# Reassignment of PSUM banks across the interaction sums and the first two top layers, with added Tensor-engine waits in the first layer

A Trainium2 kernel in raw Bass, reviewed for correctness before it was run.

## The reference

~~~python
import numpy as np
import jax
import jax.numpy as jnp
def _softmax(x, axis=-1):
    return jax.nn.softmax(x, axis=axis)
def _gelu(x):
    return jax.nn.gelu(x, approximate=True)
def _silu(x):
    return jax.nn.silu(x)
def _sigmoid(x):
    return jax.nn.sigmoid(x)
def _layernorm(x, axis=-1, eps=1e-05):
    m = jnp.mean(x, axis=axis, keepdims=True)
    v = jnp.var(x, axis=axis, keepdims=True)
    return (x - m) / jnp.sqrt(v + eps)
def _scatter_add(tgt, idx, src, axis=0):
    return tgt.at[idx].add(src)
def _segment_sum(src, seg, n):
    return jax.ops.segment_sum(src, seg, n)
kernel_name = 'mk_dlrm_tower_d1_rec_r8_32f0d0'
def setup_inputs(seed: int=0):
    np.random.seed(seed)
    _w = jnp.asarray
    def _rec_inputs():
        import jax
        import jax.numpy as jnp
        _tk = jax.random.key(seed)
        dense_ctx = jax.random.normal(jax.random.fold_in(_tk, 190), (512, 16), jnp.float32)
        ids = jnp.stack([jax.random.randint(jax.random.fold_in(_tk, 200 + f), (512,), 0, v, jnp.int32) for f, v in enumerate([1250, 1250, 1000, 1000, 1000, 12500, 12500, 1250, 12500, 1000, 1000, 125000, 125000, 1250, 12500, 12500, 12500, 1000, 125000, 125000, 125000, 12500, 12500, 1000, 125000, 12500])], axis=1)
        tbl_0 = 0.05 * jax.random.normal(jax.random.fold_in(_tk, 500 + 0), (1250, 32), jnp.float32)
        tbl_1 = 0.05 * jax.random.normal(jax.random.fold_in(_tk, 500 + 1), (1250, 32), jnp.float32)
        tbl_2 = 0.05 * jax.random.normal(jax.random.fold_in(_tk, 500 + 2), (1000, 32), jnp.float32)
        tbl_3 = 0.05 * jax.random.normal(jax.random.fold_in(_tk, 500 + 3), (1000, 32), jnp.float32)
        tbl_4 = 0.05 * jax.random.normal(jax.random.fold_in(_tk, 500 + 4), (1000, 32), jnp.float32)
        tbl_5 = 0.05 * jax.random.normal(jax.random.fold_in(_tk, 500 + 5), (12500, 32), jnp.float32)
        tbl_6 = 0.05 * jax.random.normal(jax.random.fold_in(_tk, 500 + 6), (12500, 32), jnp.float32)
        tbl_7 = 0.05 * jax.random.normal(jax.random.fold_in(_tk, 500 + 7), (1250, 32), jnp.float32)
        tbl_8 = 0.05 * jax.random.normal(jax.random.fold_in(_tk, 500 + 8), (12500, 32), jnp.float32)
        tbl_9 = 0.05 * jax.random.normal(jax.random.fold_in(_tk, 500 + 9), (1000, 32), jnp.float32)
        tbl_10 = 0.05 * jax.random.normal(jax.random.fold_in(_tk, 500 + 10), (1000, 32), jnp.float32)
        tbl_11 = 0.05 * jax.random.normal(jax.random.fold_in(_tk, 500 + 11), (125000, 32), jnp.float32)
        tbl_12 = 0.05 * jax.random.normal(jax.random.fold_in(_tk, 500 + 12), (125000, 32), jnp.float32)
        tbl_13 = 0.05 * jax.random.normal(jax.random.fold_in(_tk, 500 + 13), (1250, 32), jnp.float32)
        tbl_14 = 0.05 * jax.random.normal(jax.random.fold_in(_tk, 500 + 14), (12500, 32), jnp.float32)
        tbl_15 = 0.05 * jax.random.normal(jax.random.fold_in(_tk, 500 + 15), (12500, 32), jnp.float32)
        tbl_16 = 0.05 * jax.random.normal(jax.random.fold_in(_tk, 500 + 16), (12500, 32), jnp.float32)
        tbl_17 = 0.05 * jax.random.normal(jax.random.fold_in(_tk, 500 + 17), (1000, 32), jnp.float32)
        tbl_18 = 0.05 * jax.random.normal(jax.random.fold_in(_tk, 500 + 18), (125000, 32), jnp.float32)
        tbl_19 = 0.05 * jax.random.normal(jax.random.fold_in(_tk, 500 + 19), (125000, 32), jnp.float32)
        tbl_20 = 0.05 * jax.random.normal(jax.random.fold_in(_tk, 500 + 20), (125000, 32), jnp.float32)
        tbl_21 = 0.05 * jax.random.normal(jax.random.fold_in(_tk, 500 + 21), (12500, 32), jnp.float32)
        tbl_22 = 0.05 * jax.random.normal(jax.random.fold_in(_tk, 500 + 22), (12500, 32), jnp.float32)
        tbl_23 = 0.05 * jax.random.normal(jax.random.fold_in(_tk, 500 + 23), (1000, 32), jnp.float32)
        tbl_24 = 0.05 * jax.random.normal(jax.random.fold_in(_tk, 500 + 24), (125000, 32), jnp.float32)
        tbl_25 = 0.05 * jax.random.normal(jax.random.fold_in(_tk, 500 + 25), (12500, 32), jnp.float32)
        _rk = jax.random.fold_in(_tk, 7)
        W_top1 = 0.0606339 * jax.random.normal(jax.random.fold_in(_tk, 801), (272, 512), jnp.float32)
        W_top2 = 0.0441942 * jax.random.normal(jax.random.fold_in(_tk, 802), (512, 256), jnp.float32)
        W_top3 = 0.0625 * jax.random.normal(jax.random.fold_in(_tk, 803), (256, 1), jnp.float32)
        b_top1 = jnp.zeros((512,), jnp.float32)
        b_top2 = jnp.zeros((256,), jnp.float32)
        return (dense_ctx, ids, tbl_0, tbl_1, tbl_2, tbl_3, tbl_4, tbl_5, tbl_6, tbl_7, tbl_8, tbl_9, tbl_10, tbl_11, tbl_12, tbl_13, tbl_14, tbl_15, tbl_16, tbl_17, tbl_18, tbl_19, tbl_20, tbl_21, tbl_22, tbl_23, tbl_24, tbl_25, W_top1, b_top1, W_top2, b_top2, W_top3)
    dense_ctx, ids, tbl_0, tbl_1, tbl_2, tbl_3, tbl_4, tbl_5, tbl_6, tbl_7, tbl_8, tbl_9, tbl_10, tbl_11, tbl_12, tbl_13, tbl_14, tbl_15, tbl_16, tbl_17, tbl_18, tbl_19, tbl_20, tbl_21, tbl_22, tbl_23, tbl_24, tbl_25, W_top1, b_top1, W_top2, b_top2, W_top3 = _rec_inputs()
    def _L0_rec_setup():
        import jax, jax.numpy as jnp
        import numpy as np
        M_FIELDS = 26
        H1 = 128
        H2 = 128
        BATCH = 256
        EMB_K = 32
        def _cin_layer(x_prev, x0, W, b):
            return jnp.einsum('bik,bjk,hij->bhk', x_prev, x0, W) + b[None, :, None]
        key = jax.random.key(seed)
        k0, k1, k2, k3, k4 = jax.random.split(key, 5)
        inputs = jax.random.normal(k0, (BATCH, M_FIELDS, EMB_K), dtype=jnp.float32)
        W1 = jax.random.normal(k1, (H1, M_FIELDS, M_FIELDS), dtype=jnp.float32) * 0.05
        b1 = jax.random.normal(k2, (H1,), dtype=jnp.float32) * 0.05
        W2 = jax.random.normal(k3, (H2, H1, M_FIELDS), dtype=jnp.float32) * 0.05
        b2 = jax.random.normal(k4, (H2,), dtype=jnp.float32) * 0.05
        return {'inputs': inputs, 'W1': W1, 'b1': b1, 'W2': W2, 'b2': b2}
    _L0_rec_all = _L0_rec_setup()
    _L0_rec_in = {k: v for k, v in _L0_rec_all.items() if k in ('W1', 'b1', 'W2', 'b2')}
    del _L0_rec_all
    return {'dense_ctx': dense_ctx, 'ids': ids, 'tbl_0': tbl_0, 'tbl_1': tbl_1, 'tbl_2': tbl_2, 'tbl_3': tbl_3, 'tbl_4': tbl_4, 'tbl_5': tbl_5, 'tbl_6': tbl_6, 'tbl_7': tbl_7, 'tbl_8': tbl_8, 'tbl_9': tbl_9, 'tbl_10': tbl_10, 'tbl_11': tbl_11, 'tbl_12': tbl_12, 'tbl_13': tbl_13, 'tbl_14': tbl_14, 'tbl_15': tbl_15, 'tbl_16': tbl_16, 'tbl_17': tbl_17, 'tbl_18': tbl_18, 'tbl_19': tbl_19, 'tbl_20': tbl_20, 'tbl_21': tbl_21, 'tbl_22': tbl_22, 'tbl_23': tbl_23, 'tbl_24': tbl_24, 'tbl_25': tbl_25, 'W_top1': W_top1, 'b_top1': b_top1, 'W_top2': W_top2, 'b_top2': b_top2, 'W_top3': W_top3, 'L0_rec_W1': _L0_rec_in['W1'], 'L0_rec_b1': _L0_rec_in['b1'], 'L0_rec_W2': _L0_rec_in['W2'], 'L0_rec_b2': _L0_rec_in['b2']}
def reference(dense_ctx, ids, tbl_0, tbl_1, tbl_2, tbl_3, tbl_4, tbl_5, tbl_6, tbl_7, tbl_8, tbl_9, tbl_10, tbl_11, tbl_12, tbl_13, tbl_14, tbl_15, tbl_16, tbl_17, tbl_18, tbl_19, tbl_20, tbl_21, tbl_22, tbl_23, tbl_24, tbl_25, W_top1, b_top1, W_top2, b_top2, W_top3, L0_rec_W1, L0_rec_b1, L0_rec_W2, L0_rec_b2):
    import jax
    import jax.numpy as jnp
    def _L0_rec_ref(inputs, W1, b1, W2, b2):
        import jax, jax.numpy as jnp
        import numpy as np
        M_FIELDS = 26
        H1 = 128
        H2 = 128
        BATCH = 256
        EMB_K = 32
        def _cin_layer(x_prev, x0, W, b):
            return jnp.einsum('bik,bjk,hij->bhk', x_prev, x0, W) + b[None, :, None]
        x1 = _cin_layer(inputs, inputs, W1, b1)
        x2 = _cin_layer(x1, inputs, W2, b2)
        res = jnp.concatenate([x1, x2], axis=1)
        return jnp.sum(res, axis=-1)
    e = jnp.stack([tbl_0[ids[:, 0]], tbl_1[ids[:, 1]], tbl_2[ids[:, 2]], tbl_3[ids[:, 3]], tbl_4[ids[:, 4]], tbl_5[ids[:, 5]], tbl_6[ids[:, 6]], tbl_7[ids[:, 7]], tbl_8[ids[:, 8]], tbl_9[ids[:, 9]], tbl_10[ids[:, 10]], tbl_11[ids[:, 11]], tbl_12[ids[:, 12]], tbl_13[ids[:, 13]], tbl_14[ids[:, 14]], tbl_15[ids[:, 15]], tbl_16[ids[:, 16]], tbl_17[ids[:, 17]], tbl_18[ids[:, 18]], tbl_19[ids[:, 19]], tbl_20[ids[:, 20]], tbl_21[ids[:, 21]], tbl_22[ids[:, 22]], tbl_23[ids[:, 23]], tbl_24[ids[:, 24]], tbl_25[ids[:, 25]]], axis=1)
    z = _L0_rec_ref(e, L0_rec_W1, L0_rec_b1, L0_rec_W2, L0_rec_b2)
    z = z.reshape(z.shape[0], -1)
    h = jnp.concatenate([z, dense_ctx], axis=1)
    h = jnp.maximum(h @ W_top1 + b_top1, 0.0)
    h = jnp.maximum(h @ W_top2 + b_top2, 0.0)
    y = h @ W_top3
    return y
_drawn_inputs = setup_inputs
def setup_inputs(seed=0):
    import zlib
    import numpy as np
    out = dict(_drawn_inputs(seed))
    spreads = {'b_top1': (0.0, 0.8), 'b_top2': (0.0, 0.8)}
    factors = {'tbl_0': 8.0,
     'tbl_1': 8.0,
     'tbl_2': 8.0,
     'tbl_3': 8.0,
     'tbl_4': 8.0,
     'tbl_5': 8.0,
     'tbl_6': 8.0,
     'tbl_7': 8.0,
     'tbl_8': 8.0,
     'tbl_9': 8.0,
     'tbl_10': 8.0,
     'tbl_11': 8.0,
     'tbl_12': 8.0,
     'tbl_13': 8.0,
     'tbl_14': 8.0,
     'tbl_15': 8.0,
     'tbl_16': 8.0,
     'tbl_17': 8.0,
     'tbl_18': 8.0,
     'tbl_19': 8.0,
     'tbl_20': 8.0,
     'tbl_21': 7.526,
     'tbl_22': 8.0,
     'tbl_23': 8.0,
     'tbl_24': 8.0,
     'tbl_25': 8.0,
     'L0_rec_W1': 8.0,
     'L0_rec_W2': 3.983,
     'dense_ctx': 6.003}
    for name, (base, spread) in spreads.items():
        noise = np.random.default_rng([zlib.crc32(name.encode()), seed]).standard_normal(out[name].shape)
        drawn = base * np.exp(spread * noise) if base else spread * noise
        out[name] = jnp.asarray(drawn.astype(out[name].dtype))
    for name, factor in factors.items():
        out[name] = (out[name] * factor).astype(out[name].dtype)
    return out
~~~

## The kernel before

This version failed with a data race:

~~~text
PsumBankConflict: PSUM bank conflict (core 0): Activation READ(z_ps) and the earlier PE WRITE(z_ps) both use PSUM bank 4, partitions 0-31, and nothing orders them: the earlier instruction is PE instruction #198 and engine Activation is only synchronized with PE instructions through #193. Two engines may not access one 2048-byte PSUM bank within the same 32-partition quadrant at the same time, reads included and whether or not their bytes overlap (here partitions 0-127 on PE and 0-127 on Activation): the bank is one single-ported RAM per partition and the hardware does not arbitrate. On trn2 the NEFF runs to completion and NRT reports TRAINIUM_NC_ERROR_TYPE_PSUM_COLLISION (NRT_EXEC_COMPLETED_WITH_ERR, code 1004), a colliding read can return corrupted data and a colliding Activation or DVE write is mostly dropped; measured for every pairing of a PE write, an Activation read or write and a DVE read or write in one block, clean across quadrants and across banks. Order the two with a semaphore wait, or put them on different banks. (neuron-cc's scheduler fences such pairs, in a pass concourse does not run; Tile serializes the accesses to each PSUM bank.)
Prior Instruction I-1697 :  PE Matmult out=[dt.float32@z_ps_set:[[512, 128], [1, 128]]] in=[dt.float32@across_set+256:[[384, 109], [1, 128]], dt.float32@room_w_set+4864:[[4992, 109], [1, 128]]] start_tensor_calc=False stop_tensor_calc=True tile_size=(128, 128) tile_position=(0, 0)  update:S[s_z1_ps]++1
[cut]
~~~

~~~python
from contextlib import ExitStack
import concourse.bass as bass
from concourse import mybir
F32 = mybir.dt.float32
I32 = mybir.dt.int32
ALU = mybir.AluOpType
ACT = mybir.ActivationFunctionType
P = 128
QUARTERS = 4
ROWS = P // QUARTERS
def tri(j):
    return j * (j + 1) // 2
def dlrm_tower(nc, dense, ids, tables, W_top1, b_top1, W_top2, b_top2, W_top3, W1, b1, W2, b2, out):
    BATCH, ND = dense.shape
    NF = ids.shape[1]
    K = tables[0].shape[1]
    H = W1.shape[0]
    H1, H2 = W_top2.shape
    BLOCKS = BATCH // P
    assert H == P and K == P // QUARTERS and BATCH % P == 0 and H1 % P == 0 and H2 % P == 0
    M1, M2 = H1 // P, H2 // P
    HALF = NF // 2
    assert NF == 2 * HALF and tri(HALF) + 1 <= 96
    NP = tri(HALF)
    ALONE = 96
    ROWS_OF = [ALONE, ALONE + HALF]
    NCH = 2
    NL = NF + 1
    WIDE = NL * QUARTERS
    PER = 4
    GROUPS = ROWS // PER
    NG = NCH * GROUPS
    RING = 4
    assert PER * WIDE <= 512 and NG % RING == 0
    SHORT, SPLIT, MOVED, HOST = 7, 7, 8, 9
    assert tri(SHORT) <= 32 < tri(SPLIT + 1) <= 64 and tri(MOVED + 1) <= 64 and tri(HOST + 1) <= 64
    MOVES = 5
    N_OWN = HALF - HOST
    PER_CHUNK = N_OWN + HALF
    Z1 = NCH * PER_CHUNK
    N_CROSS = (HALF - 1) // QUARTERS
    assert N_CROSS * QUARTERS == HALF - 1
    N_SLOTS = Z1 + 2 + N_CROSS
    def own(c, l):
        return c * PER_CHUNK + l - HOST
    def cross(c, m):
        return c * PER_CHUNK + N_OWN + m
    STAY = [(own(c, l), c, HALF * c + l, tri(l + 1)) for c in range(NCH) for l in range(HOST + 1, HALF)] + \
           [(cross(c, m), c, HALF * (1 - c) + m, NP + 1) for c in range(NCH) for m in range(SPLIT + 2, HALF)]
    MOVE = [(cross(c, m), c, HALF * (1 - c) + m, k) for c in range(NCH)
            for m, k in [(m, ALONE + tri(SHORT)) for m in range(SHORT)] +
            [(SPLIT, P), (SPLIT + 1, ALONE + tri(SPLIT + 1) - 32)]] + \
           [(own(c, HOST), c, HALF * c + HOST, 64 + tri(MOVED + 1)) for c in range(NCH)]
    EARLY = 6
    FIRST = 5
    SPREAD_AT = [12, 13, 14, 15, 22, 23, 24, 25]
    PARTS = [0, HALF, NF]
    CUTS = [0, HALF, NF - 3, NF]
    NCUT = len(CUTS) - 1
    SAME = HALF * (HALF + 1)
    FW = SAME + HALF * HALF + 1
    with ExitStack() as ctx:
        def sb(name, shape, dt=F32):
            return ctx.enter_context(nc.sbuf_tensor(name, shape, dt))
        def bank(name):
            return ctx.enter_context(nc.psum_tensor(name, [P, 512], F32))
        def sem(name):
            return ctx.enter_context(nc.semaphore(name))
        idx = sb("idx", [P, BLOCKS, NF], I32)
        idx_now = sb("idx_now", [P, NF], I32)
        emb = sb("emb", [P, NF, K])
        embT = sb("embT", [P, ROWS, NF])
        diag = sb("diag", [P, ROWS, NF + 1, QUARTERS])
        pairs = [sb(f"pairs{c}", [P, ROWS, ROWS_OF[c]]) for c in range(NCH)]
        room_t = sb("room_t", [P, NCH, NL, P])
        T = [room_t[:, c, :, :] for c in range(NCH)]
        w2t = room_t[:, :, :, :].rearrange("p c l h -> p (c l) h")[:, 0:NF, :]
        across = sb("across", [P, N_CROSS, P])
        w1_nat = sb("w1_nat", [P, NF, NF])
        w1f = sb("w1f", [P, FW])
        F = sb("F", [P, NF, FW])
        same = F[:, :, 0:SAME].rearrange("p c (r s) -> p c r s", s=HALF + 1)
        mixed = F[:, :, SAME:FW - 1].rearrange("p c (b a) -> p c b a", a=HALF)
        room_w = sb("room_w", [P, max(N_SLOTS * P, H * NF)])
        w2_nat = room_w[:, 0:H * NF].rearrange("p (i l) -> p i l", l=NF)
        w12 = room_w[:, 0:N_SLOTS * P].rearrange("p (s h) -> p s h", h=P)
        w12t = sb("w12t", [P, N_SLOTS, P])
        zero = sb("zero", [P, 1])
        one = sb("one", [P, 1])
        top1 = sb("top1", [P, 2, H1])
        top1d = sb("top1d", [ND + 1, H1])
        top2 = sb("top2", [P, M1, H2])
        top3 = sb("top3", [P, M2])
        b2_sb = sb("b2_sb", [P, 1])
        kb2 = sb("kb2", [P, 1])
        bt2 = sb("bt2", [P, M2])
        dense_nat = sb("dense_nat", [P, BLOCKS, ND + 1])
        denseT = sb("denseT", [ND + 1, BLOCKS, P])
        ident = sb("ident", [P, P])
        z = sb("z", [P, 2, P])
        h1 = sb("h1", [P, M1, P])
        h2 = sb("h2", [P, M2, P])
        y = sb("y", [1, P])
        ring = [bank(f"ring{n}") for n in range(RING)]
        z_ps = bank("z_ps")
        h1_ps = bank("h1_ps")
        h2_ps = bank("h2_ps")
        turn_ps = [h1_ps, h2_ps, z_ps, bank("turn_ps")]
        y_ps = h2_ps[0:1, M2 * P:(M2 + 1) * P]
        s_ids = sem("s_ids")
        s_w1 = sem("s_w1")
        s_w2 = sem("s_w2")
        s_dense = sem("s_dense")
        s_top = sem("s_top")
        s_ident0 = sem("s_ident0")
        s_ident = sem("s_ident")
        s_idx = sem("s_idx")
        s_emb = [sem(f"s_emb{f}") for f in range(NF)]
        s_room = sem("s_room")
        s_set = sem("s_set")
        s_clear = sem("s_clear")
        s_w1f0 = sem("s_w1f0")
        s_w1f = sem("s_w1f")
        s_turned = sem("s_turned")
        s_pairs = sem("s_pairs")
        s_fold = sem("s_fold")
        s_packed = sem("s_packed")
        s_w12t = sem("s_w12t")
        s_kb2 = sem("s_kb2")
        s_diag = sem("s_diag")
        s_dT_ps = sem("s_dT_ps")
        s_dT = sem("s_dT")
        s_w2t_ps = sem("s_w2t_ps")
        s_w2t = sem("s_w2t")
        s_F_ps = sem("s_F_ps")
        s_F = sem("s_F")
        s_w12_ps = sem("s_w12_ps")
        s_w12 = [sem("s_w12_act"), sem("s_w12_dve")]
        s_T_ps = sem("s_T_ps")
        s_T = sem("s_T")
        s_z2_ps = sem("s_z2_ps")
        s_z1_ps = sem("s_z1_ps")
        s_z2 = sem("s_z2")
        s_z1 = sem("s_z1")
        s_h1_ps = sem("s_h1_ps")
        s_h1 = sem("s_h1")
        s_h2_ps = sem("s_h2_ps")
        s_h2 = sem("s_h2")
        s_y_ps = sem("s_y_ps")
        s_y = sem("s_y")
        s_out = sem("s_out")
        W12_BATCHES = [range(n, min(n + 4, N_SLOTS)) for n in range(0, N_SLOTS, 4)]
        W2_BATCHES = [range(n, min(n + 4, NF)) for n in range(0, NF, 4)]
        NTOP = 7
        block = ctx.enter_context(nc.Block())
        @block.sync
        def _(sp):
            sp.dma_start(idx[:, :, :], ids.rearrange("(q p) f -> p q f", p=P)).then_inc(s_ids, 16)
            sp.dma_start(room_w[0:P // 2, 0:H * NF], W2.rearrange("h i l -> h (i l)")[0:P // 2, :]).then_inc(s_w2, 16)
            sp.dma_start(w1_nat[:, :, :], W1).then_inc(s_w1, 16)
            sp.dma_start(w1f[:, FW - 1:FW], b1.rearrange("(p o) -> p o", o=1)).then_inc(s_w1, 16)
            sp.dma_start(dense_nat[:, :, 0:ND], dense.rearrange("(q p) d -> p q d", p=P)).then_inc(s_dense, 16)
            sp.dma_start(top1[:, :, :], W_top1[0:2 * P, :].rearrange("(c p) n -> p c n", p=P)).then_inc(s_top, 16)
            sp.dma_start(top1d[0:ND, :], W_top1[2 * P:2 * P + ND, :]).then_inc(s_top, 16)
            sp.dma_start(top1d[ND:ND + 1, :], b_top1.rearrange("(o n) -> o n", o=1)).then_inc(s_top, 16)
            sp.dma_start(top2[:, :, :], W_top2.rearrange("(c p) n -> p c n", p=P)).then_inc(s_top, 16)
            sp.dma_start(b2_sb[:, :], b2.rearrange("(p o) -> p o", o=1)).then_inc(s_top, 16)
            with nc.allow_non_contiguous_dma(reason="a few hundred words"):
                sp.dma_start(bt2[:, :], b_top2.rearrange("(c p) -> p c", p=P)).then_inc(s_top, 16)
                sp.dma_start(top3[:, :], W_top3.rearrange("(c p) o -> p (c o)", p=P)).then_inc(s_top, 16)
            with nc.sync.Fori(0, BLOCKS) as b:
                sp.wait_ge(s_y, b + 1)
                sp.dma_start(out[bass.ds(b * P, P), :].rearrange("p o -> o p"), y[:, :]).then_inc(s_out, 16)
            sp.wait_ge(s_out, 16 * BLOCKS)
        @block.gpsimd
        def _(pool):
            nc.gpsimd.memset(ident[:, :], 0.0).then_inc(s_ident0, 1)
            pool.wait_ge(s_ident0, 1)
            nc.gpsimd.affine_select(out=ident[:, :], in_=ident[:, :], compare_op=ALU.not_equal, fill=1.0, base=0,
                                    pattern=[[-1, P]], channel_multiplier=1).then_inc(s_ident, 1)
            def gathers(b, later):
                for part in range(len(PARTS) - 1):
                    pool.wait_ge(s_idx, b * (len(PARTS) - 1) + part + 1)
                    if later:
                        pool.sem_inc(s_room, 1)
                    for f in range(PARTS[part], PARTS[part + 1]):
                        nc.gpsimd.indirect_dma_start(emb[:, f, :], None, tables[f],
                                                     bass.IndirectOffsetOnAxis(ap=idx_now[:, f:f + 1], axis=0)
                                                     ).then_inc(s_emb[f], 16)
            gathers(0, False)
            with nc.gpsimd.Fori(1, BLOCKS) as b:
                gathers(b, True)
        @block.scalar
        def _(act):
            act.dma_start(room_w[P // 2:P, 0:H * NF], W2.rearrange("h i l -> h (i l)")[P // 2:P, :]).then_inc(s_w2, 16)
            act.wait_ge(s_set, 1)
            nc.scalar.copy(diag[:, :, :, :].rearrange("p r l q -> p (r l q)"),
                           zero[:, 0:1].to_broadcast([P, ROWS * NL * QUARTERS])).then_inc(s_clear, 1)
            act.wait_ge(s_clear, 1)
            for q in range(QUARTERS):
                last = nc.scalar.copy(diag[q * ROWS:(q + 1) * ROWS, :, NF, q],
                                      one[q * ROWS:(q + 1) * ROWS, 0:1].to_broadcast([ROWS, ROWS]))
            last.then_inc(s_clear, 1)
            act.wait_ge(s_dT_ps, 1)
            nc.scalar.copy(denseT[:, :, :].rearrange("p b (r q) -> p b q r", q=QUARTERS),
                           h1_ps[0:ND + 1, :].rearrange("p (b q r) -> p b q r", b=BLOCKS, q=QUARTERS)).then_inc(s_dT, 1)
            def keep_w2t(n):
                batch = W2_BATCHES[n]
                act.wait_ge(s_w2t_ps, n + 1)
                nc.scalar.copy(w2t[:, batch[0]:batch[-1] + 1, :], turn_ps[n % 2 + 1][:, 0:len(batch) * P].rearrange(
                    "p (l h) -> p l h", h=P)).then_inc(s_w2t, 1)
            def spread(b, part, q):
                f0, f1 = CUTS[part], CUTS[part + 1]
                quarter = slice(q * ROWS, (q + 1) * ROWS)
                if q == 0:
                    act.wait_ge(s_turned, NF * b + f1)
                last = nc.scalar.copy(diag[quarter, :, f0:f1, q], embT[quarter, :, f0:f1])
                if q == QUARTERS - 1:
                    last.then_inc(s_diag, 1)
            keep_w2t(0)
            keep_w2t(1)
            for c in range(NF):
                act.wait_ge(s_F_ps, c + 1)
                nc.scalar.copy(F[:, c, :], ring[c % RING][:, 0:FW]).then_inc(s_F, 1)
                if c % 4 == 3 and c // 4 + 2 < len(W2_BATCHES):
                    keep_w2t(c // 4 + 2)
                if c in SPREAD_AT:
                    part, q = divmod(SPREAD_AT.index(c), QUARTERS)
                    spread(0, part, q)
            for part in range(len(SPREAD_AT) // QUARTERS, NCUT):
                for q in range(QUARTERS):
                    spread(0, part, q)
            act.wait_ge(s_top, 16 * NTOP)
            nc.scalar.mul(kb2[:, :], b2_sb[:, :], float(K)).then_inc(s_kb2, 1)
            def keep_T(b, first, end):
                for n in range(first, end):
                    c, g = divmod(n, GROUPS)
                    act.wait_ge(s_T_ps, NG * b + n + 1)
                    rows = ROWS_OF[c]
                    src = ring[n % RING][0:rows, 0:PER * WIDE].rearrange("p (r l q) -> p l r q", r=PER, q=QUARTERS)
                    dst = T[c][0:rows, :, g * PER * QUARTERS:(g + 1) * PER * QUARTERS].rearrange(
                        "p l (r q) -> p l r q", q=QUARTERS)
                    nc.scalar.copy(dst, src).then_inc(s_T, 1)
            def keep_z(b):
                act.wait_ge(s_z2_ps, b + 1)
                nc.scalar.activation(z[:, 1, :], z_ps[:, P:2 * P], ACT.Identity, bias=kb2[:, 0:1]).then_inc(s_z2, 1)
                act.wait_ge(s_z1_ps, b + 1)
                nc.scalar.copy(z[:, 0, :], z_ps[:, 0:P]).then_inc(s_z1, 1)
            def relu1(b):
                for m in range(M1):
                    act.wait_ge(s_h1_ps, M1 * b + m + 1)
                    nc.scalar.activation(h1[:, m, :], h1_ps[:, m * P:(m + 1) * P], ACT.Relu).then_inc(s_h1, 1)
            def relu2(b):
                for m in range(M2):
                    act.wait_ge(s_h2_ps, M2 * b + m + 1)
                    nc.scalar.activation(h2[:, m, :], h2_ps[:, m * P:(m + 1) * P], ACT.Relu,
                                         bias=bt2[:, m:m + 1]).then_inc(s_h2, 1)
            def keep_y(b, later=True):
                act.wait_ge(s_y_ps, b + 1)
                if later:
                    act.wait_ge(s_out, 16 * b)
                nc.scalar.copy(y[:, :].rearrange("p (q r) -> p r q", q=QUARTERS),
                               y_ps.rearrange("p (r q) -> p r q", q=QUARTERS)).then_inc(s_y, 1)
            keep_T(0, 0, NG)
            for n in range(0, len(W12_BATCHES), 2):
                slots = W12_BATCHES[n]
                act.wait_ge(s_w12_ps, n + 1)
                nc.scalar.copy(w12[:, slots[0]:slots[-1] + 1, :], turn_ps[n % 4][:, 0:len(slots) * P].rearrange(
                    "p (s h) -> p s h", h=P)).then_inc(s_w12[0], 1)
            act.wait_ge(s_kb2, 1)
            def tail_of(b, later=True):
                for part in range(NCUT):
                    for q in range(QUARTERS):
                        spread(b + 1, part, q)
                keep_z(b)
                keep_T(b + 1, 0, GROUPS)
                relu1(b)
                keep_T(b + 1, GROUPS, GROUPS + GROUPS // 2)
                relu2(b)
                keep_T(b + 1, GROUPS + GROUPS // 2, NG)
                keep_y(b, later)
            tail_of(0, False)
            with nc.scalar.Fori(1, BLOCKS - 1) as b:
                tail_of(b)
            keep_z(BLOCKS - 1)
            relu1(BLOCKS - 1)
            relu2(BLOCKS - 1)
            keep_y(BLOCKS - 1)
        @block.vector
        def _(dve):
            nc.vector.memset(zero[:, :], 0.0)
            nc.vector.memset(one[:, :], 1.0).then_inc(s_set, 1)
            dve.wait_ge(s_ids, 16)
            for part in range(len(PARTS) - 1):
                fields = slice(PARTS[part], PARTS[part + 1])
                nc.vector.tensor_copy(idx_now[:, fields], idx[:, 0, fields]).then_inc(s_idx, 1)
            nc.vector.memset(dense_nat[:, :, ND:ND + 1], 1.0)
            nc.vector.memset(across[:, :, :], 0.0)
            for c in range(NCH):
                nc.vector.memset(pairs[c][:, :, NP:NP + 1], 1.0)
                nc.vector.memset(pairs[c][:, :, NP + 1:ALONE], 0.0)
            nc.vector.memset(w12t[:, :, :], 0.0).then_inc(s_set, 1)
            def turn(b, f, last_block):
                dve.wait_ge(s_emb[f], 16 * (b + 1))
                nc.vector.transpose(embT[:, :, f], emb[:, f, :]).then_inc(s_turned, 1)
                if f + 1 in PARTS and not last_block:
                    fields = slice(PARTS[PARTS.index(f + 1) - 1], f + 1)
                    ids_next = idx[:, bass.ds(b + 1, 1), fields].rearrange("p o f -> p (o f)") if not isinstance(b, int) else idx[:, b + 1, fields]
                    nc.vector.tensor_copy(idx_now[:, fields], ids_next).then_inc(s_idx, 1)
            def multiply(b, f):
                c, j = divmod(f, HALF)
                f0 = HALF * c
                dve.wait_ge(s_turned, NF * b + f + 1)
                last = nc.vector.tensor_tensor(pairs[c][:, :, tri(j):tri(j + 1)], embT[:, :, f0:f + 1],
                                               embT[:, :, f:f + 1].to_broadcast([P, ROWS, j + 1]), ALU.mult)
                if j == HALF - 1:
                    last.then_inc(s_pairs, 1)
            def products(b, c, later, first=0, end=HALF, last_block=False):
                if later and c == 0:
                    dve.wait_ge(s_pairs, NCH * b)
                for j in range(first, end + (end == HALF)):
                    f = HALF * c + j
                    if j < HALF:
                        if later and f in CUTS:
                            dve.wait_ge(s_diag, NCUT * (b - 1) + 1 + CUTS.index(f))
                        turn(b, f, last_block)
                    if j == 0:
                        if later:
                            dve.wait_ge(s_T_ps, NG * b - NG + GROUPS * (c + 1))
                        if c == 1:
                            nc.vector.tensor_copy(pairs[1][:, :, ALONE:ALONE + HALF], embT[:, :, 0:HALF])
                    else:
                        multiply(b, f - 1)
            def pack(b):
                def move(c):
                    own_l, cross_l = HALF * c, HALF * (1 - c)
                    nc.vector.tensor_copy(T[c][ALONE:ALONE + tri(SHORT), cross_l:cross_l + SHORT, :],
                                          T[c][0:tri(SHORT), own_l:own_l + SHORT, :])
                    nc.vector.tensor_copy(T[c][ALONE:P, cross_l + SPLIT, :], T[c][0:32, own_l + SPLIT, :])
                    left = tri(SPLIT + 1) - 32
                    return nc.vector.tensor_copy(T[c][ALONE:ALONE + left, cross_l + SPLIT + 1, :],
                                                 T[c][32:32 + left, own_l + SPLIT, :])
                def move_to_host(c):
                    return nc.vector.tensor_copy(T[c][64:64 + tri(MOVED + 1), HALF * c + HOST, :],
                                                 T[c][0:tri(MOVED + 1), HALF * c + MOVED, :])
                dve.wait_ge(s_T, NG * b + GROUPS)
                move(0).then_inc(s_packed, 1)
                move_to_host(0).then_inc(s_packed, 1)
                dve.wait_ge(s_T, NG * b + NG)
                alone = T[1][ALONE:ALONE + HALF, HALF:NF, :]
                for q in range(QUARTERS):
                    nc.vector.tensor_copy(across[q * ROWS:q * ROWS + HALF, :, :], alone[:, q * N_CROSS:(q + 1) * N_CROSS, :])
                nc.vector.tensor_copy(T[0][ALONE:ALONE + HALF, NF, :], alone[:, HALF - 1, :]).then_inc(s_packed, 1)
                move(1).then_inc(s_packed, 1)
                dve.wait_ge(s_packed, MOVES * b + 3)
                move_to_host(1).then_inc(s_packed, 1)
            def own_rows(c, l0, l1, j, n):
                at = tri(j)
                if l1 <= SHORT:
                    return [(w12t[:, cross(c, l0):cross(c, l1), ALONE + at:ALONE + at + n], 0, n)]
                if l0 == SPLIT:
                    low = max(0, min(n, 32 - at))
                    return [(w12t[:, cross(c, l0 + k):cross(c, l0 + k) + 1, ALONE + at + i0 - 32 * k:ALONE + at + i1 - 32 * k],
                             i0, i1) for k, i0, i1 in ((0, 0, low), (1, low, n)) if i0 < i1]
                if l0 == MOVED:
                    return [(w12t[:, own(c, HOST):own(c, HOST) + 1, 64 + at:64 + at + n], 0, n)]
                return [(w12t[:, own(c, l0):own(c, l1), at:at + n], 0, n)]
            def ranges(l0):
                ends = ((0, SHORT), (SPLIT, MOVED), (MOVED, HOST), (HOST, HALF))
                return [(max(a, l0), b) for a, b in ends if max(a, l0) < b]
            def F_own(c, w, a, b):
                w = slice(HALF * c + w.start, HALF * c + w.stop) if isinstance(w, slice) else HALF * c + w
                if c == 0:
                    return same[:, w, a, b]
                return same[:, w, b, slice(a.start + 1, a.stop + 1) if isinstance(a, slice) else a + 1]
            def join_own(c, step):
                swap = "p i l -> p l i"
                for j in range(HALF):
                    if step == 0:
                        for l0, l1 in [r for r in ranges(j) if r[0] == j]:
                            for rows, i0, i1 in own_rows(c, j, j + 1, j, j + 1):
                                last = nc.vector.tensor_copy(rows[:, 0, :], F_own(c, j, j, slice(i0, i1)))
                        for l0, l1 in ranges(j + 1):
                            for rows, i0, i1 in own_rows(c, l0, l1, j, j + 1):
                                second = F_own(c, j, slice(l0, l1), slice(i0, i1))
                                last = nc.vector.tensor_tensor(rows, F_own(c, slice(l0, l1), j, slice(i0, i1)),
                                                               second if c == 0 else second.rearrange(swap), ALU.add)
                    elif j > 0:
                        for l0, l1 in ranges(j):
                            for rows, i0, i1 in own_rows(c, l0, l1, j, j):
                                third = F_own(c, slice(i0, i1), slice(l0, l1), j)
                                last = nc.vector.tensor_tensor(rows, rows, third.rearrange(swap), ALU.add)
                return last
            def join_cross(c, step):
                swap = "p i l -> p l i"
                for j in range(HALF):
                    rows = w12t[:, cross(c, 0):cross(c, HALF), tri(j):tri(j) + j + 1]
                    if step == 0 and c == 0:
                        last = nc.vector.tensor_tensor(rows, same[:, HALF:NF, j, 0:j + 1], mixed[:, j, :, 0:j + 1], ALU.add)
                    elif step == 0:
                        last = nc.vector.tensor_tensor(rows, same[:, 0:HALF, 0:j + 1, j + 1],
                                                       mixed[:, HALF + j, 0:j + 1, :].rearrange(swap), ALU.add)
                    elif j > 0:
                        third = mixed[:, 0:j, :, j] if c == 0 else mixed[:, HALF:HALF + j, j, :]
                        rows = rows[:, :, 0:j]
                        last = nc.vector.tensor_tensor(rows, rows, third.rearrange(swap), ALU.add)
                if step == 0:
                    other = slice(HALF * (1 - c), HALF * (2 - c))
                    last = nc.vector.tensor_copy(w12t[:, cross(c, 0):cross(c, HALF), NP:NP + 1], F[:, other, FW - 1:FW])
                return last
            products(0, 0, False, 0, FIRST)
            dve.wait_ge(s_w1, 32)
            w1_same = w1f[:, 0:SAME].rearrange("p (r s) -> p r s", s=HALF + 1)
            w1_mixed = w1f[:, SAME:FW - 1].rearrange("p (b a) -> p b a", a=HALF)
            turned = w1_nat[:, :, :].rearrange("p a b -> p b a")
            flat = w1_nat[:, :, :].rearrange("p a b -> p (a b)")
            nc.vector.tensor_tensor(w1_mixed, w1_nat[:, HALF:NF, 0:HALF], turned[:, HALF:NF, 0:HALF], ALU.add)
            nc.vector.tensor_tensor(w1_same[:, :, 0:HALF], w1_nat[:, 0:HALF, 0:HALF], turned[:, 0:HALF, 0:HALF],
                                    ALU.add).then_inc(s_w1f0, 1)
            dve.wait_ge(s_w1f0, 1)
            for r in range(HALF):
                b_r = HALF + r
                last = nc.vector.tensor_tensor(w1_same[:, r, r + 1:HALF + 1], w1_nat[:, b_r, b_r:NF],
                                               turned[:, b_r, b_r:NF], ALU.add)
            last.then_inc(s_w1f0, 1)
            dve.wait_ge(s_w1f0, 2)
            nc.vector.tensor_copy(w1f[:, 0:SAME:HALF + 2], flat[:, 0:HALF * (NF + 1) - NF:NF + 1])
            nc.vector.tensor_copy(w1f[:, 1:SAME:HALF + 2], flat[:, HALF * (NF + 1):NF * NF:NF + 1]).then_inc(s_w1f, 1)
            products(0, 0, False, FIRST)
            products(0, 1, False, 0, EARLY)
            dve.wait_ge(s_set, 2)
            dve.wait_ge(s_F, HALF)
            join_own(0, 0).then_inc(s_fold, 1)
            dve.wait_ge(s_fold, 1)
            join_own(0, 1)
            products(0, 1, False, EARLY)
            dve.wait_ge(s_w1f, 1)
            for j in range(HALF):
                nc.vector.tensor_copy(w12t[:, Z1, tri(j):tri(j + 1)], w1_same[:, j, 0:j + 1])
                nc.vector.tensor_copy(w12t[:, Z1 + 1, tri(j):tri(j + 1)], w1_same[:, 0:j + 1, j + 1])
            nc.vector.tensor_copy(w12t[:, Z1, NP:NP + 1], w1f[:, FW - 1:FW])
            nc.vector.tensor_copy(w12t[:, Z1, ALONE:ALONE + HALF], w1_mixed[:, HALF - 1, :])
            for q in range(QUARTERS):
                nc.vector.tensor_copy(w12t[:, Z1 + 2:N_SLOTS, q * ROWS:q * ROWS + HALF],
                                      w1_mixed[:, q * N_CROSS:(q + 1) * N_CROSS, :])
            dve.wait_ge(s_F, NF)
            join_cross(0, 0)
            join_cross(1, 0)
            join_own(1, 0).then_inc(s_fold, 1)
            dve.wait_ge(s_fold, 2)
            join_cross(0, 1)
            join_cross(1, 1)
            join_own(1, 1).then_inc(s_w12t, 1)
            for n in range(1, len(W12_BATCHES), 2):
                slots = W12_BATCHES[n]
                dve.wait_ge(s_w12_ps, n + 1)
                nc.vector.tensor_copy(w12[:, slots[0]:slots[-1] + 1, :], turn_ps[n % 4][:, 0:len(slots) * P].rearrange(
                    "p (s h) -> p s h", h=P)).then_inc(s_w12[1], 1)
            with nc.vector.Fori(1, BLOCKS - 1) as b:
                products(b, 0, True)
                pack(b - 1)
                products(b, 1, True)
            products(BLOCKS - 1, 0, True, last_block=True)
            pack(BLOCKS - 2)
            products(BLOCKS - 1, 1, True, last_block=True)
            pack(BLOCKS - 1)
        @block.tensor
        def _(pe):
            pe.wait_ge(s_ident, 1)
            pe.wait_ge(s_dense, 16)
            pe.wait_ge(s_set, 2)
            for b in range(BLOCKS):
                last = nc.tensor.transpose(h1_ps[0:ND + 1, b * P:(b + 1) * P], dense_nat[:, b, :], ident[:, :])
            last.then_inc(s_dT_ps, 1)
            pe.wait_ge(s_w2, 32)
            def turn_w2(n):
                batch = W2_BATCHES[n]
                if n >= 2:
                    pe.wait_ge(s_w2t, n - 1)
                for l in batch:
                    last = nc.tensor.transpose(turn_ps[n % 2 + 1][:, (l - batch[0]) * P:(l - batch[0] + 1) * P],
                                               w2_nat[:, :, l], ident[:, :])
                last.then_inc(s_w2t_ps, 1)
            turn_w2(0)
            turn_w2(1)
            pe.wait_ge(s_w1f, 1)
            for c in range(NF):
                pe.wait_ge(s_w2t, c // 4 + 1)
                if c >= RING:
                    pe.wait_ge(s_F, c - RING + 1)
                nc.tensor.matmul(ring[c % RING][:, 0:FW], w2t[:, c, :], w1f[:, :],
                                 start=True, stop=True).then_inc(s_F_ps, 1)
                if c % 4 == 1 and c // 4 + 2 < len(W2_BATCHES):
                    turn_w2(c // 4 + 2)
            def sums(b, first, end, fresh=False):
                for n in range(first, end):
                    c, g = divmod(n, GROUPS)
                    if n == first:
                        pe.wait_ge(s_pairs, NCH * b + c + 1)
                    if n == 0:
                        pe.wait_ge(s_diag, NCUT * (b + 1))
                    if not fresh or n >= RING:
                        pe.wait_ge(s_T, NG * b + n - RING + 1)
                    for i in range(PER):
                        r = g * PER + i
                        last = nc.tensor.matmul(ring[n % RING][0:ROWS_OF[c], i * WIDE:(i + 1) * WIDE], pairs[c][:, r, :],
                                                diag[:, r, :, :], start=True, stop=True)
                    last.then_inc(s_T_ps, 1)
            def weigh(b):
                o = z_ps[:, P:2 * P]
                pe.wait_ge(s_T, NG * b + NG)
                for i, (slot, c, l, k) in enumerate(STAY):
                    nc.tensor.matmul(o, w12[0:k, slot, :], T[c][0:k, l, :], start=(i == 0), stop=False)
                pe.wait_ge(s_packed, MOVES * (b + 1))
                for i, (slot, c, l, k) in enumerate(MOVE):
                    last = nc.tensor.matmul(o, w12[0:k, slot, :], T[c][0:k, l, :], start=False, stop=(i == len(MOVE) - 1))
                last.then_inc(s_z2_ps, 1)
                o = z_ps[:, 0:P]
                k = ALONE + HALF
                nc.tensor.matmul(o, w12[0:k, Z1, :], T[0][0:k, NF, :], start=True, stop=False)
                nc.tensor.matmul(o, w12[0:NP, Z1 + 1, :], T[1][0:NP, NF, :], start=False, stop=False)
                for i in range(N_CROSS):
                    last = nc.tensor.matmul(o, w12[0:k, Z1 + 2 + i, :], across[0:k, i, :], start=False,
                                            stop=(i == N_CROSS - 1))
                last.then_inc(s_z1_ps, 1)
            def layer1(b, dense_block):
                for m in range(M1):
                    o = h1_ps[:, m * P:(m + 1) * P]
                    cols = slice(m * P, (m + 1) * P)
                    nc.tensor.matmul(o, top1d[:, cols], dense_block, start=True, stop=False)
                    if m == 0:
                        pe.wait_ge(s_z2, b + 1)
                    nc.tensor.matmul(o, top1[:, 1, cols], z[:, 1, :], start=False, stop=False)
                    if m == 0:
                        pe.wait_ge(s_z1, b + 1)
                    nc.tensor.matmul(o, top1[:, 0, cols], z[:, 0, :], start=False, stop=True).then_inc(s_h1_ps, 1)
            def layer2(b):
                for m in range(M2):
                    for c in range(M1):
                        if m == 0:
                            pe.wait_ge(s_h1, M1 * b + c + 1)
                        last = nc.tensor.matmul(h2_ps[:, m * P:(m + 1) * P], top2[:, c, m * P:(m + 1) * P], h1[:, c, :],
                                                start=(c == 0), stop=(c == M1 - 1))
                    last.then_inc(s_h2_ps, 1)
            def layer3(b):
                for m in range(M2):
                    pe.wait_ge(s_h2, M2 * b + m + 1)
                    last = nc.tensor.matmul(y_ps, top3[:, m:m + 1], h2[:, m, :], start=(m == 0), stop=(m == M2 - 1))
                last.then_inc(s_y_ps, 1)
            pe.wait_ge(s_F, NF)
            pe.wait_ge(s_clear, 2)
            sums(0, 0, GROUPS, True)
            sums(0, GROUPS, NG, True)
            pe.wait_ge(s_w12t, 1)
            pe.wait_ge(s_dT, 1)
            for n, slots in enumerate(W12_BATCHES):
                if n >= 4:
                    pe.wait_ge(s_w12[n % 2], n // 2 - 1)
                for i, slot in enumerate(slots):
                    last = nc.tensor.transpose(turn_ps[n % 4][:, i * P:(i + 1) * P], w12t[:, slot, :], ident[:, :])
                last.then_inc(s_w12_ps, 1)
            for side in range(2):
                pe.wait_ge(s_w12[side], (len(W12_BATCHES) + 1 - side) // 2)
            pe.wait_ge(s_top, 16 * NTOP)
            with nc.tensor.Fori(0, BLOCKS - 1) as b:
                weigh(b)
                sums(b + 1, 0, GROUPS)
                layer1(b, denseT[:, bass.ds(b, 1), :].rearrange("p o n -> p (o n)"))
                sums(b + 1, GROUPS, GROUPS + GROUPS // 2)
                layer2(b)
                sums(b + 1, GROUPS + GROUPS // 2, NG)
                layer3(b)
            weigh(BLOCKS - 1)
            layer1(BLOCKS - 1, denseT[:, BLOCKS - 1, :])
            layer2(BLOCKS - 1)
            layer3(BLOCKS - 1)
def kernel(**inputs):
    import numpy as np
    import concourse.bacc as bacc
    from concourse.bass_utils import run_bass_kernel_spmd as run
    nc = bacc.Bacc("TRN2", target_bir_lowering=False, num_devices=1)
    arrays, aps = {}, {}
    for name, value in inputs.items():
        a = np.ascontiguousarray(value)
        arrays[f"in_{name}"] = a
        aps[name] = nc.dram_tensor(f"in_{name}", a.shape, mybir.dt.from_np(a.dtype), kind="ExternalInput").ap()
    batch, fields = aps["ids"].shape
    out = nc.dram_tensor("out_y", (batch, 1), F32, kind="ExternalOutput").ap()
    dlrm_tower(nc, aps["dense_ctx"], aps["ids"], [aps[f"tbl_{f}"] for f in range(fields)],
               aps["W_top1"], aps["b_top1"], aps["W_top2"], aps["b_top2"], aps["W_top3"],
               aps["L0_rec_W1"], aps["L0_rec_b1"], aps["L0_rec_W2"], aps["L0_rec_b2"], out)
    return run(nc, [arrays], core_ids=[0]).results[0]["out_y"]
~~~

## The change

The two interaction results now accumulate in separate banks, `z2_ps` and `z1_ps`, so the Scalar engine can evacuate the first while the Tensor engine still builds the second. The first two top layers alternate their output slices between two banks (`h1_at`, `h2_at`), so a slice is read from one bank while the next is written in the other. The spare transpose bank is given up to stay within eight banks. New waits in `layer1` hold a bank's reuse until its previous slice has been read.

~~~diff
--- before.py
+++ after.py
@@ -101,12 +101,15 @@
         h1 = sb("h1", [P, M1, P])
         h2 = sb("h2", [P, M2, P])
         y = sb("y", [1, P])
         ring = [bank(f"ring{n}") for n in range(RING)]
-        z_ps = bank("z_ps")
+        z2_ps = bank("z2_ps")
+        z1_ps = bank("z1_ps")
         h1_ps = bank("h1_ps")
         h2_ps = bank("h2_ps")
-        turn_ps = [h1_ps, h2_ps, z_ps, bank("turn_ps")]
+        turn_ps = [h1_ps, h2_ps, z2_ps, z1_ps]
+        h1_at = [(h1_ps, z1_ps)[m % 2][:, m * P:(m + 1) * P] for m in range(M1)]
+        h2_at = [(h2_ps, z2_ps)[m % 2][:, m * P:(m + 1) * P] for m in range(M2)]
         y_ps = h2_ps[0:1, M2 * P:(M2 + 1) * P]
         s_ids = sem("s_ids")
         s_w1 = sem("s_w1")
         s_w2 = sem("s_w2")
@@ -242,19 +245,19 @@
                         "p l (r q) -> p l r q", q=QUARTERS)
                     nc.scalar.copy(dst, src).then_inc(s_T, 1)
             def keep_z(b):
                 act.wait_ge(s_z2_ps, b + 1)
-                nc.scalar.activation(z[:, 1, :], z_ps[:, P:2 * P], ACT.Identity, bias=kb2[:, 0:1]).then_inc(s_z2, 1)
+                nc.scalar.activation(z[:, 1, :], z2_ps[:, 0:P], ACT.Identity, bias=kb2[:, 0:1]).then_inc(s_z2, 1)
                 act.wait_ge(s_z1_ps, b + 1)
-                nc.scalar.copy(z[:, 0, :], z_ps[:, 0:P]).then_inc(s_z1, 1)
+                nc.scalar.copy(z[:, 0, :], z1_ps[:, 0:P]).then_inc(s_z1, 1)
             def relu1(b):
                 for m in range(M1):
                     act.wait_ge(s_h1_ps, M1 * b + m + 1)
-                    nc.scalar.activation(h1[:, m, :], h1_ps[:, m * P:(m + 1) * P], ACT.Relu).then_inc(s_h1, 1)
+                    nc.scalar.activation(h1[:, m, :], h1_at[m], ACT.Relu).then_inc(s_h1, 1)
             def relu2(b):
                 for m in range(M2):
                     act.wait_ge(s_h2_ps, M2 * b + m + 1)
-                    nc.scalar.activation(h2[:, m, :], h2_ps[:, m * P:(m + 1) * P], ACT.Relu,
+                    nc.scalar.activation(h2[:, m, :], h2_at[m], ACT.Relu,
                                          bias=bt2[:, m:m + 1]).then_inc(s_h2, 1)
             def keep_y(b, later=True):
                 act.wait_ge(s_y_ps, b + 1)
                 if later:
@@ -506,17 +509,17 @@
                         last = nc.tensor.matmul(ring[n % RING][0:ROWS_OF[c], i * WIDE:(i + 1) * WIDE], pairs[c][:, r, :],
                                                 diag[:, r, :, :], start=True, stop=True)
                     last.then_inc(s_T_ps, 1)
             def weigh(b):
-                o = z_ps[:, P:2 * P]
+                o = z2_ps[:, 0:P]
                 pe.wait_ge(s_T, NG * b + NG)
                 for i, (slot, c, l, k) in enumerate(STAY):
                     nc.tensor.matmul(o, w12[0:k, slot, :], T[c][0:k, l, :], start=(i == 0), stop=False)
                 pe.wait_ge(s_packed, MOVES * (b + 1))
                 for i, (slot, c, l, k) in enumerate(MOVE):
                     last = nc.tensor.matmul(o, w12[0:k, slot, :], T[c][0:k, l, :], start=False, stop=(i == len(MOVE) - 1))
                 last.then_inc(s_z2_ps, 1)
-                o = z_ps[:, 0:P]
+                o = z1_ps[:, 0:P]
                 k = ALONE + HALF
                 nc.tensor.matmul(o, w12[0:k, Z1, :], T[0][0:k, NF, :], start=True, stop=False)
                 nc.tensor.matmul(o, w12[0:NP, Z1 + 1, :], T[1][0:NP, NF, :], start=False, stop=False)
                 for i in range(N_CROSS):
@@ -524,9 +527,13 @@
                                             stop=(i == N_CROSS - 1))
                 last.then_inc(s_z1_ps, 1)
             def layer1(b, dense_block):
                 for m in range(M1):
-                    o = h1_ps[:, m * P:(m + 1) * P]
+                    o = h1_at[m]
+                    if m > 0:
+                        pe.wait_ge(s_z1, b + 1)
+                    if m > 1:
+                        pe.wait_ge(s_h1, M1 * b + m - 1)
                     cols = slice(m * P, (m + 1) * P)
                     nc.tensor.matmul(o, top1d[:, cols], dense_block, start=True, stop=False)
                     if m == 0:
                         pe.wait_ge(s_z2, b + 1)
@@ -538,9 +545,9 @@
                 for m in range(M2):
                     for c in range(M1):
                         if m == 0:
                             pe.wait_ge(s_h1, M1 * b + c + 1)
-                        last = nc.tensor.matmul(h2_ps[:, m * P:(m + 1) * P], top2[:, c, m * P:(m + 1) * P], h1[:, c, :],
+                        last = nc.tensor.matmul(h2_at[m], top2[:, c, m * P:(m + 1) * P], h1[:, c, :],
                                                 start=(c == 0), stop=(c == M1 - 1))
                     last.then_inc(s_h2_ps, 1)
             def layer3(b):
                 for m in range(M2):
~~~

## The check

The check is the build for the chip, then a run in the instruction-level simulator with its race detector on. The run must end, and the outputs must be finite and agree with the reference within bounds. The ways it can end:

A. it passes
B. a data race: two accesses to the same memory (SBUF, PSUM or DRAM) that nothing orders, a PSUM bank conflict among them
C. a semaphore race: a wait that different increments can meet, or an increment or clear that is not ordered with a wait and can change what the wait sees
D. deadlock or hang: instructions wait on each other for ever, whether the build finds the cycle, the simulator stops, or the run times out
E. NaN or inf turns up in an output or on the way
F. wrong values: finite, but they differ from the reference by more than the check allows
G. a read of memory that was never written or still holds another tile's data, or an access out of bounds
H. the build refuses the kernel: no space, an operand or instruction that the hardware rules do not allow, or a check of the builder such as low-precision accumulation
I. the chip stops the program with an error

## The review, before the run

Numbers used: BLOCKS=4, M1=4, M2=2, NG=16, GROUPS=8, N_SLOTS=39 (ten W12 batches). PSUM holds four ring banks plus `z2_ps`, `z1_ps`, `h1_ps` and `h2_ps`, which is eight. No use of the old `z_ps` remains.

**The reported conflict.** `keep_z` reads `z2_ps[:, 0:P]` after `s_z2_ps`, while the PE writes the z1 sum into `z1_ps`. The banks differ, so the pair is gone. The next PE write to `z2_ps` is `h2_at[1]` in `layer2`. It follows `pe.wait_ge(s_z2, b + 1)` in `layer1`.

**Layer 1.** Slices m=0,2 lie in `h1_ps` and m=1,3 in `z1_ps`.
- m=1 shares a bank with the z1 read. `if m > 0: pe.wait_ge(s_z1, b + 1)` stands before its first matmul.
- m=2 waits for `s_h1 >= 4b+1` (relu 0 done), and m=3 for `4b+2` (relu 1 done). Each is the last reader of the bank about to be written.
- `h1_ps` and `z1_ps` are next written in block b+1, after `layer2(b)` has waited for `s_h1 >= 4b+4`.

**Layers 2 and 3.**
- `relu2` m=0 reads `h2_ps` while the PE writes m=1 in `z2_ps`.
- The `y_ps` matmuls return to `h2_ps` only after `s_h2 >= 2b+1`.
- `weigh(b+1)` returns to `z2_ps` after `s_h2 >= 2b+2`.
- `keep_y(b)` reads `h2_ps`. The next write there, `layer2(b+1)` m=0, waits for `s_h1 >= 4(b+1)+1`, which ACT raises after `keep_y(b)` in its own order.

**Setup use of the same banks.**
- `turn_w2` uses `h2_ps` and `z2_ps`. The matmul loop ends having waited for `s_w2t >= 7`, so all seven batches have been read.
- `h1_ps` is reused for W12 after `s_dT`.
- W12 puts ACT on `h1_ps`/`z2_ps` and DVE on `h2_ps`/`z1_ps`. Batch n>=4 waits for batch n-4, and both sides must reach 5 before `weigh(0)`.

**Accumulation bits.** The Trainium skill's PSUM page says a group's first matmul clears the written bits of its whole bank in the quadrants it writes. No two groups are open at once in one bank: z2, z1, each h slice and y all finish before another start there. Clearing touches bits, not data.

**Deadlock.** The new waits need ACT to reach `relu1(b)`. Before it ACT needs `keep_T(b+1, 0, GROUPS)`, whose sums the PE issues before `layer1(b)`. `spread(b+1)` needs the DVE turns of block b+1. Those of fields 13 to 25 need `pack(b)`, which needs T copies already made before this tail. No cycle.

**Other buffers over the trips.**
- T is overwritten only after `s_z1_ps`, and the PE waited for all `MOVES*(b+1)` packs before finishing.
- `pairs`, `diag` and `embT` are guarded by `s_T_ps`, `keep_T` and `s_diag` with matching block offsets.
- Ring bank n in block b+1 waits for the copy four groups earlier.
- `idx_now` is rewritten after every gather of its part has landed.
- `y` waits for `s_out >= 16*b`.
- `s_top` receives seven increments of 16, equal to NTOP.

**Values.** Triples i<=j<=l collect F_l(ij), F_j(il) and, for i<j, F_i(jl), with the diagonal counted once. Moved rows agree between `own_rows` and `pack`: 28 rows at 96, 32+4 rows for SPLIT, 45 rows at 64. The bias row and `kb2 = K*b2` are right. The r*4+q column order is the same in T, `denseT` and the final copy. Arithmetic is fp32 throughout. Rows read by the matmuls are written, and unused weights are zeroed.

**Least trusted place.** The double-duty banks `z1_ps` and `z2_ps` from block 1 on, since the earlier run stopped in block 0. Each pair there is closed by the waits above.

Chances: A 86%, B 5%, C 1%, D 2%, E 1%, F 3%, G 1%, H 1%, I 0%.

Forecast: A

## The result

The version passed the check.

## Why

The earlier run decides where the danger lay. Its message says `Activation READ(z_ps) and the earlier PE WRITE(z_ps) both use PSUM bank 4`, with the Scalar engine `only synchronized with PE instructions through #193`. The Scalar engine read the finished z2 columns while the Tensor engine wrote z1 columns beside them. Disjoint columns did not help, because the rule goes by bank and 32-partition quadrant.

**z2 against z1.** `weigh` now takes `o = z2_ps[:, 0:P]` and then `o = z1_ps[:, 0:P]`. The early read after `s_z2_ps` therefore meets no write in its own bank. Separate columns of one bank would have kept the old conflict.

**Layer 1.** The old `h1_ps[:, m * P:(m + 1) * P]` had the same shape of fault: slice 0 could be read while slice 1 was written. The message shown names only the `z_ps` pair, so a failure here was not seen in a run. Now slices 0 and 2 use `h1_ps`, and 1 and 3 use `z1_ps`. The line `pe.wait_ge(s_h1, M1 * b + m - 1)` gives 4b+1 for m=2 and 4b+2 for m=3. These are the ReLU reads of slices 0 and 1, the last readers of the two banks. A count lower by one could be met before that reader finished, and the pair would be unordered.

**Slice 1 against the z1 copy.** Both are in `z1_ps`. At m=0 the Tensor engine already executes `pe.wait_ge(s_z1, b + 1)` before its last matmul, ahead of slice 1 in program order. The added wait under `if m > 0:` repeats that guarantee.

**Layers 2 and 3.** Slice 1 of layer 2 goes to `z2_ps`, whose z2 read was waited for in layer 1 through `s_z2`. `y_ps` lies in `h2_ps`. Its first matmul follows `pe.wait_ge(s_h2, M2 * b + m + 1)` with m=0, so the ReLU read of slice 0 is over. The ReLU of slice 1 may still run, but in `z2_ps`. Placing `y_ps` in `z2_ps` under the same waits would bring the two together.

**Across trips.** `weigh(b+1)` rewrites `z2_ps` after `layer3(b)` waited for `s_h2` at 2b+2, and `z1_ps` after `layer2(b)` waited for `s_h1` at 4b+4. The same 4b+4 frees `h1_ps`. `keep_y(b)` precedes `relu1(b+1)` in Scalar order, and `layer2(b+1)` waits for the latter before writing `h2_ps`.

**Setup.** The bank list `[h1_ps, h2_ps, z2_ps, z1_ps]` keeps the transpose ring at four banks and the total at eight. Batch n of the ten, from n=4 on, waits through `pe.wait_ge(s_w12[n % 2], n // 2 - 1)` for batch n-4, in the same bank. Both sides must reach 5 before the block loop.

**Progress and values.** The new `s_h1` waits need `relu1(b)`, which before the last block comes after `keep_T(b + 1, 0, GROUPS)`. The Tensor engine issues those sums before `layer1`, so no cycle arises. Only PSUM locations and waits changed, and no two accumulation groups are open in one bank at once.

The pass does not show which waits are needed one by one, nor what each bank move does alone. No version with only part of the change was run.

## On a chip

The pass leaves open the agreement of silicon's fp32 results with the bounds, and the speed, since alternating banks and extra waits may or may not hide the evacuations; nothing shown measures either. On collisions, the PSUM page of the Trainium skill reports that accesses by two engines to different banks ran clean on trn2, so the moves to different banks are the part most likely to carry over.

## The review in hindsight

The forecast was right. The deciding step was to follow each of the four non-ring banks to its next writer, across the block boundary as well as inside a block. The steps "m=2 waits for `s_h1 >= 4b+1`" and "`weigh(b+1)` returns to `z2_ps` after `s_h2 >= 2b+2`" closed the bank reuse with numbers.

Looking past the one reported conflict was also right. Layers 1 and 2 had the same pattern of reading one slice while writing the next, and a message that names one conflict does not show the others.

One point was left unsaid. For slice 1 the review correctly places `if m > 0: pe.wait_ge(s_z1, b + 1)` before the first matmul. The wait inside the m=0 trip already stands earlier in the same instruction stream, so the new line is redundant. The conclusion does not change, but a reader could think the kernel depends on that line.

## What to carry to other kernels

When a PSUM bank conflict is reported, look for every other place where one engine reads a finished slice while another writes a neighbouring slice of the same bank, because the report may name only one of them. The Trainium skill's PSUM page gives the unit as bank and 32-partition quadrant, so disjoint columns protect nothing. When banks are given a second duty, list each bank's writers and readers in order through the next loop trip, and match each new writer to a wait whose count covers the last reader.
